# A change to a kernel

A Trainium2 kernel in raw Bass. Each change is traced through the code before it is run; then its result is given, and at the end why.

## The inputs

The reference program's inputs, by name, type and shape:

~~~text
x: float32 [4, 512, 128]
ctx_1024: float32 [4, 32, 128]
L0_xattn_Wq: float32 [128, 128]
L0_xattn_Wk: float32 [128, 128]
L0_xattn_Wv: float32 [128, 128]
L0_xattn_gru_wih: float32 [384, 128]
L0_xattn_gru_whh: float32 [384, 128]
L0_xattn_gru_bih: float32 [384]
L0_xattn_gru_bhh: float32 [384]
L0_xattn_slot_norm_w: float32 [128]
L0_xattn_input_norm_w: float32 [128]
L0_ffn_Wg: float32 [128, 8]
L0_ffn_W1: float32 [8, 128, 512]
L0_ffn_W2: float32 [8, 512, 128]
~~~

## The kernel

This version passes the check below. Parts that the changes do not touch are left out, as marked.

~~~python
import concourse.bass as bass
from concourse import mybir
from contextlib import ExitStack
def slot_attention_and_switch_ffn(
    nc: bass.Bass,
    x: bass.AP,
    ctx_in: bass.AP,
    Wq: bass.AP,
    Wk: bass.AP,
    Wv: bass.AP,
    wih: bass.AP,
    whh: bass.AP,
    bih: bass.AP,
    bhh: bass.AP,
    slot_w: bass.AP,
    input_w: bass.AP,
    Wg: bass.AP,
    W1: bass.AP,
    W2: bass.AP,
    out: bass.AP,
):
    f32 = mybir.dt.float32
    f32r = mybir.dt.float32r
    bf16 = mybir.dt.bfloat16
    ALU = mybir.AluOpType
    ACT = mybir.ActivationFunctionType
    AX = mybir.AxisListType.X
    P = 128
    B, N, D = x.shape
    M = ctx_in.shape[1]
    G3 = wih.shape[0]
    E = Wg.shape[1]
    H = W1.shape[2]
    CAP = N // E
    NG = 2
    BG = B // NG
    C = N // P
    CG = BG * C
    J = H // P
    NP = E // 2
    KG = BG * M
    NH = N // 2
    HS = [(hf, i) for hf in range(2) for i in range(BG)]
    SQ = 32
    NB = NH // SQ
    ITERS = 3
    HALVES = ITERS * NG
    EPS_RMS = 1e-6
    EPS_ATT = 1e-6
    EPS_LN = 1e-5
    SCALE = float(D) ** -0.5
    STEPS = NG * NP
    DROPPED = 1024.0
    ctx = ExitStack()
    with ctx:
        def sb(name, shape, dt=f32):
            return ctx.enter_context(nc.sbuf_tensor(name, shape, dt))
        def sem(name):
            return ctx.enter_context(nc.semaphore(name))
        def sems(name, n):
            return [sem(f"{name}{i}") for i in range(n)]
        x_tok = sb("x_tok", [P, B * C, D])
# ... lines 63 to 77 left out
        kvT = sb("kvT", [P, 2, B * M])
        Msc = sb("Msc", [P, B * M])
        VW = [sb(f"VW{g}", [P, G3]) for g in range(NG)]
        W1_t = sb("W1_t", [P, E, H])
# ... lines 82 to 85 left out
        mean_w = sb("mean_w", [P, M])
        fold = sb("fold", [P, P])
        tri = sb("tri", [P, P], bf16)
        ones_b = sb("ones_b", [P, P], bf16)
        slot_iota = sb("slot_iota", [P, N])
        pair_iota = sb("pair_iota", [P, NP])
        rev = sb("rev", [P, CG, E])
        mhalf = sb("mhalf", [P, B * C])
        stats = sb("stats", [P, B * C, 6])
# ... lines 95 to 99 left out
        rho_c = sb("rho_c", [P, 1])
        mse = [sb(f"mse{g}", [P, NB]) for g in range(NG)]
        rho = [sb(f"rho{g}", [P, NB]) for g in range(NG)]
        rhoT = [sb(f"rhoT{g}", [P, NH]) for g in range(NG)]
        sc = [sb(f"sc{g}", [P, NH]) for g in range(NG)]
        smax = [sb(f"smax{g}", [P, 1]) for g in range(NG)]
        nmax = [sb(f"nmax{g}", [P, 1]) for g in range(NG)]
        omax = [sb(f"omax{g}", [KG, 1]) for g in range(NG)]
        esum = [sb(f"esum{g}", [P, 1]) for g in range(NG)]
        einv = [sb(f"einv{g}", [P, 1]) for g in range(NG)]
        ex = sc
        denc = [sb(f"denc{g}", [P, NB]) for g in range(NG)]
        deni = [sb(f"deni{g}", [P, NB]) for g in range(NG)]
        attn = [sb(f"attn{g}", [P, NH]) for g in range(NG)]
        msT = attn
        r_b = sb("r_b", [P, B, N])
        z_b = sb("z_b", [P, B, N])
# ... lines 117 to 141 left out
        y_sb = sb("y_sb", [P, NP, BG, D])
        y_tok = sb("y_tok", [P, CG, D])
        row_of = sb("row_of", [P, CG], mybir.dt.uint32)
        y_rows = nc.dram_tensor("y_rows", [BG * E * CAP, D], f32)
        y_hi = sb("y_hi", [P, 2, B, D], f32r)
# ... lines 147 to 155 left out
        ps = ctx.enter_context(nc.psum_tensor("ps", [P, 8, N], f32))
        bank = [ps[:, i, :] for i in range(8)]
        gate_bank = [ps[:, 2 * i:2 * i + 2, :] for i in range(BG)]
        RV = [a[:, :, 0:NH] for a in gate_bank]
        HV = [a[:, :, NH:N] for a in gate_bank]
        ZV = [ps[:, 2 * (BG + i):2 * (BG + i) + 2, 0:NH] for i in range(BG)]
        sc_ps, ms_ps = bank[4][:, NH:N], bank[5][:, NH:N]
        sum_ps, den_ps = bank[6][:, NH:NH + 1], bank[7][:, NH:N]
        acc_bank = [bank[4], bank[5]]
        back2_bank = [bank[4], bank[5], bank[0], bank[1]]
        choice_bank = [bank[6], bank[0]]
        row_bank = [bank[4], bank[5]]
        disp_bank = [bank[2], bank[3], bank[0], bank[1]]
        x_bank = [bank[6], bank[7]]
        norm_bank = [ps[:, 6, :], ps[:, 7, :], ps[:, 6, :], None]
        late_x_bank = [bank[1], bank[0]]
        vw_bank = [bank[2], bank[3]]
        hid_bank = [bank[2], bank[3]]
        y_bank = [bank[6], bank[7]]
        back_bank = [bank[0], bank[1], bank[2], bank[3]]
        x_in = sems("x_in", B)
        ctx_in_s, wkv_in, wq_in, wih_in, whh_in = (sem(n) for n in ("ctx_ld", "wkv_ld", "wq_ld", "wih_ld", "whh_ld"))
        norms_in, bias_in, wg_in = sem("norms_ld"), sem("bias_ld"), sem("wg_ld")
        w1_in, w2_in = sem("w1_ld"), sem("w2_ld")
        out_done = sem("out_done")
        ysb, y_put, idx, y_zero = (sem(n) for n in ("ysb", "y_put", "idx", "y_zero"))
        y_got = sems("y_got", BG)
        pool_set, dve_set, fold_set = (sem(n) for n in ("pool_set", "dve_set", "fold_set"))
        xstat, xmv, xrstd, xnorm, xnT, hinit, xTp, xTc = (
            sem(n) for n in ("xstat", "xmv", "xrstd", "xnorm", "xnT", "hinit", "xTp", "xTc"))
        cssq, crho, cnorm, wtr, wtr_c, kv_p, kv_c, m_p, m_c, vw_p, vw_c, hb_set = (
            sem(n) for n in ("cssq", "crho", "cnorm", "wtr", "wtr_c", "kv_p", "kv_c", "m_p", "m_c", "vw_p", "vw_c", "hb_set"))
        names = ["h_ready", "sq", "ms", "msT", "mse", "rho", "rhoT", "smax", "nmax", "exp", "einv",
                 "den", "denT", "denc", "deni", "rdT", "attn", "omax", "fmx", "fold",
                 "rh", "xn", "zp", "tr", "hn", "hb", "q", "tz", "zh", "n", "c"]
        S = [{k: sem(f"{k}_{'AB'[g]}") for k in names} for g in range(NG)]
        x2T, x2P, x2st, x2mv, x2rs, x2nm, x2ln, x2c, xhi, xlv = (
            sem(n) for n in ("x2T", "x2P", "x2st", "x2mv", "x2rs", "x2nm", "x2ln", "x2c", "xhi", "xlv"))
        lgP, lmx, dl, gl, lx, ls, gt, fi, fm, mk, posP, pl = (
            sem(n) for n in ("lgP", "lmx", "dl", "gl", "lx", "ls", "gt", "fi", "fm", "mk", "posP", "pl"))
        dsp, xeP, xeC, srP, srC, cmb, hidP, hidC, yP, yh, yl, accP, accD, oTs, oTv, backP, go, fin = (
            sem(n) for n in ("dsp", "xeP", "xeC", "srP", "srC", "cmb", "hidP", "hidC", "yP", "yh", "yl",
                             "accP", "accD", "oTs", "oTv", "backP", "go", "fin"))
        block = ctx.enter_context(nc.Block())
        def batch(g, i):
            return BG * g + i
        def halves(a):
            return a.rearrange("p (f n) -> p f n", f=2)
        @block.sync
        def _(sp):
            def load_x(b):
                sp.dma_start(x_tok[:, b * C:(b + 1) * C, :],
                             x[b].rearrange("(c p) d -> p c d", p=P)).then_inc(x_in[b], 16)
            load_x(0)
            load_x(1)
            sp.dma_start(Wq_t[:, :], Wq).then_inc(wq_in, 16)
# ... lines 212 to 231 left out
        def _(pool):
            nc.gpsimd.memset(ident[:, :], 0.0).then_inc(pool_set, 1)
            nc.gpsimd.memset(tri[:, :], 1.0).then_inc(pool_set, 1)
            pool.wait_ge(pool_set, 2)
            nc.gpsimd.affine_select(out=ident[:, :], in_=ident[:, :], compare_op=ALU.not_equal, fill=1.0,
                                    base=0, pattern=[[-1, P]], channel_multiplier=1).then_inc(pool_set, 1)
            nc.gpsimd.affine_select(out=tri[:, :], in_=tri[:, :], compare_op=ALU.is_gt, fill=0.0,
                                    base=0, pattern=[[1, P]], channel_multiplier=-1).then_inc(pool_set, 1)
            nc.gpsimd.iota(slot_iota[:, :], [[1, N]], base=0, channel_multiplier=0,
                           allow_small_or_imprecise_dtypes=True).then_inc(pool_set, 1)
            nc.gpsimd.iota(pair_iota[:, :], [[P, NP]], base=0, channel_multiplier=1,
                           allow_small_or_imprecise_dtypes=True).then_inc(pool_set, 1)
            nc.gpsimd.iota(rev[:, :, :], [[0, CG], [-1, E]], base=E, channel_multiplier=0,
                           allow_small_or_imprecise_dtypes=True).then_inc(pool_set, 1)
            pool.wait_ge(pool_set, 4)
            for k in range(2):
                nc.gpsimd.tensor_copy(fold[:, k * KG:(k + 1) * KG], ident[:, 0:KG]).then_inc(fold_set, 1)
            pool.wait_ge(fold_set, 2)
            for k in range(2):
                nc.gpsimd.tensor_tensor(fold[:, k * KG:(k + 1) * KG], fold[:, k * KG:(k + 1) * KG],
                                        ident[:, KG:P], ALU.add).then_inc(fold_set, 1)
            pool.wait_ge(dve_set, 3)
            pool.wait_ge(cssq, 1)
            nc.gpsimd.tensor_scalar(rho_c[:, :], ssq[:, :], 1.0 / D, EPS_RMS, ALU.mult, ALU.add).then_inc(crho, 1)
            pool.wait_ge(crho, 1)
            nc.gpsimd.tensor_tensor(rho_c[:, :], rho_c[:, :], mhalf[:, 0:1], ALU.pow).then_inc(crho, 1)
            def x_rstd(b):
                cs = slice(b * C, (b + 1) * C)
                pool.wait_ge(xmv, (b + 1) * C)
                nc.gpsimd.tensor_scalar(rstd[:, cs], mv[:, cs, 1], 1.0, EPS_LN, ALU.mult, ALU.add).then_inc(xrstd, 1)
                pool.wait_ge(xrstd, 2 * b + 1)
                nc.gpsimd.tensor_tensor(rstd[:, cs], rstd[:, cs], mhalf[:, 0:C], ALU.pow).then_inc(xrstd, 1)
            x_rstd(0)
            x_rstd(1)
            def rho_step(g, t):
                s = S[g]
                pool.wait_ge(s["msT"], t + 1)
                nc.gpsimd.tensor_scalar(mse[g][:, :], msT[g][:, :].rearrange("p (j q) -> p j q", q=SQ)[:, :, 0],
                                        1.0, EPS_RMS, ALU.mult, ALU.add).then_inc(s["mse"], 1)
                pool.wait_ge(s["mse"], t + 1)
                nc.gpsimd.tensor_tensor(rho[g][:, :], mse[g][:, :], mhalf[:, 0:NB], ALU.pow).then_inc(s["rho"], 1)
            def x2_rstd(b):
                cs = slice(b * C, (b + 1) * C)
                pool.wait_ge(x2mv, (b + 1) * C)
                nc.gpsimd.tensor_scalar(rstd[:, cs], mv[:, cs, 1], 1.0, EPS_LN, ALU.mult, ALU.add).then_inc(x2rs, 1)
                pool.wait_ge(x2rs, 2 * b + 1)
                nc.gpsimd.tensor_tensor(rstd[:, cs], rstd[:, cs], mhalf[:, 0:C], ALU.pow).then_inc(x2rs, 1)
            x_rstd(2)
            rho_step(0, 0)
            x_rstd(3)
            for half in range(HALVES - 1):
                ot, og = divmod(half + 1, NG)
                rho_step(og, ot)
            for b in range(B):
                x2_rstd(b)
            nc.gpsimd.memset(y_tok[:, :, :], 0.0).then_inc(y_zero, 1)
            def fetch_rows(b):
                for n in range(b * C, (b + 1) * C):
                    nc.gpsimd.indirect_dma_start(
                        out=y_tok[:, n, :], out_offset=None, in_=y_rows.ap(),
                        in_offset=bass.IndirectOffsetOnAxis(ap=row_of[:, n:n + 1], axis=0),
                        bounds_check=BG * E * CAP - 1, oob_is_err=False).then_inc(y_got[b], 16)
            pool.wait_ge(y_zero, 1)
            pool.wait_ge(idx, BG)
            pool.wait_ge(y_put, 16 * NP)
            fetch_rows(0)
            fetch_rows(1)
        @block.scalar
        def _(act):
            act.dma_start(ctx_t[:, :], ctx_in.rearrange("b m d -> (b m) d")).then_inc(ctx_in_s, 16)
            act.dma_start(norm_rows[0:1, :], slot_w.rearrange("(a d) -> a d", d=D)).then_inc(norms_in, 16)
            act.dma_start(norm_rows[1:2, :], input_w.rearrange("(a d) -> a d", d=D)).then_inc(norms_in, 16)
            act.dma_start(Wk_t[:, :], Wk).then_inc(wkv_in, 16)
            act.dma_start(Wv_t[:, :], Wv).then_inc(wkv_in, 16)
            act.wait_ge(pool_set, 4)
            nc.scalar.activation(ident_r[:, :], ident[:, :], ACT.Copy)
            def x_out(b):
                act.wait_ge(xTp, b + 1)
                nc.scalar.activation(xT[:, b, :], (x_bank[b] if b < 2 else late_x_bank[b - 2])[:, :],
                                     ACT.Copy).then_inc(xTc, 1)
            x_out(0)
            x_out(1)
            act.wait_ge(wtr, 3)
            nc.scalar.activation(WkvT[:, :, :], bank[0][:, 0:2 * P].rearrange("p (a d) -> p a d", d=D),
                                 ACT.Copy).then_inc(wtr_c, 1)
# ... lines 317 to 323 left out
            def square(g, i, t):
                s, b = S[g], batch(g, i)
                act.wait_ge(s["h_ready"], BG * t + i + 1)
                nc.scalar.activation(h2[:, b, :], h[:, b, :], ACT.Square, scale=0.5).then_inc(s["sq"], 1)
            def first_slots(b):
                act.wait_ge(xnT, b + 1)
                if b < 3:
                    nc.scalar.activation(h[:, b, :], norm_bank[b], ACT.Copy, scale=2.0).then_inc(S[b // BG]["h_ready"], 1)
                else:
                    nc.scalar.activation(halves(h[:, b, :]), ZV[0], ACT.Copy, scale=2.0).then_inc(S[b // BG]["h_ready"], 1)
            def vw_out(g):
                act.wait_ge(vw_p, g + 1)
                nc.scalar.activation(VW[g][:, :], vw_bank[g][:, 0:G3], ACT.Copy).then_inc(vw_c, 1)
            def wih_out():
                act.wait_ge(wtr, 5)
                nc.scalar.activation(wihT[:, :], bank[2][:, 0:G3], ACT.Copy).then_inc(wtr_c, 1)
            def exps(g, t):
                s = S[g]
                act.wait_ge(s["nmax"], t + 1)
                nc.scalar.activation(ex[g][:, :], sc[g][:, :], ACT.Exp, bias=nmax[g][:, 0:1],
                                     accum_out=esum[g][:, 0:1]).then_inc(s["exp"], 1)
            def reset(g, i, t):
                s, b, k = S[g], batch(g, i), BG * t + i + 1
                act.wait_ge(s["rh"], k)
                nc.scalar.activation(halves(r_b[:, b, :]), RV[i], ACT.Tanh, bias=half_b[:, 0:1],
                                     scale=0.5).then_inc(s["tr"], 1)
            def bias_n(g, i, t):
                s, k = S[g], BG * t + i + 1
                act.wait_ge(s["hn"], k)
                nc.scalar.activation(HV[i], HV[i], ACT.Identity, bias=half_b[:, 2:3]).then_inc(s["hb"], 1)
            def update(g, i, t):
                s, b, k = S[g], batch(g, i), BG * t + BG - i
                act.wait_ge(s["zp"], k)
                nc.scalar.activation(halves(z_b[:, b, :]), ZV[i], ACT.Tanh, bias=half_b[:, 1:2],
                                     scale=0.5).then_inc(s["tz"], 1)
            def candidate(g, i, t):
                s, b, k = S[g], batch(g, i), BG * t + i + 1
                act.wait_ge(s["xn"], k)
                nc.scalar.activation(halves(n_b[:, b, :]), HV[i], ACT.Tanh, bias=cols[:, 2:3]).then_inc(s["n"], 1)
            def x2_out(b):
                cs = slice(b * C, (b + 1) * C)
                act.wait_ge(x2P, b + 1)
                nc.scalar.activation(x2_tok[:, cs, :], back2_bank[b][:, :].rearrange("p (c d) -> p c d", d=D),
                                     ACT.Copy).then_inc(x2c, 1)
            def x2_norm(b):
                act.wait_ge(x2nm, b + 1)
                for c in range(b * C, (b + 1) * C):
                    nc.scalar.activation(xln[:, c, :], x2_tok[:, c, :], ACT.Identity, bias=nmr[:, c:c + 1],
                                         scale=rstd[:, c:c + 1]).then_inc(x2ln, 1)
            def x_high(b):
                cs = slice(b * C, (b + 1) * C)
                act.wait_ge(x2ln, (b + 1) * C)
                nc.scalar.activation(x_hi[:, cs, :], xln[:, cs, :], ACT.Copy).then_inc(xhi, 1)
            def gate_exp(g):
                cs = slice(g * CG, (g + 1) * CG)
                act.wait_ge(gl, g + 1)
                nc.scalar.activation(lex[:, cs, :], lg[:, cs, :], ACT.Exp).then_inc(lx, 1)
            def dispatched_out(b):
                act.wait_ge(xeP, b + 1)
                nc.scalar.activation(xe[:, :, b, :], disp_bank[b][:, :].rearrange("p (e c) -> p e c", c=CAP),
                                     ACT.Copy).then_inc(xeC, 1)
            def rows_out(b):
                act.wait_ge(srP, b - BG + 1)
                nc.scalar.activation(srow[:, b, :], row_bank[b % BG][:, :], ACT.Copy).then_inc(srC, 1)
            def gelu_table():
                act.wait_ge(dve_set, 3)
                nc.scalar.activation(gelu_one[:, :], mhalf[:, 0:1], ACT.Gelu_apprx_tanh)
            wih_out()
            first_slots(0)
            square(0, 0, 0)
            first_slots(1)
            square(0, 1, 0)
            vw_out(0)
            vw_out(1)
            act.wait_ge(hb_set, 3)
            bias_n(0, 0, 0)
            first_slots(2)
            bias_n(0, 1, 0)
            exps(0, 0)
            square(1, 0, 0)
            first_slots(3)
            square(1, 1, 0)
            for half in range(HALVES - 1):
                t, g = divmod(half, NG)
                ot, og = divmod(half + 1, NG)
                reset(g, 0, t)
                reset(g, 1, t)
                update(g, 1, t)
                update(g, 0, t)
                candidate(g, 0, t)
                candidate(g, 1, t)
                exps(og, ot)
                bias_n(og, 0, ot)
                if t + 1 < ITERS:
                    square(g, 0, t + 1)
                    square(g, 1, t + 1)
                bias_n(og, 1, ot)
            t, g = ITERS - 1, NG - 1
            reset(g, 0, t)
            reset(g, 1, t)
            update(g, 1, t)
            update(g, 0, t)
# ... lines 426 to 439 left out
            def gelu(s):
                if s == 1:
                    act.wait_ge(x2T, B)
                if s >= 2:
                    act.wait_ge(yP, s - 1)
                for e in range(2):
                    act.wait_ge(hidP, 2 * s + e + 1)
                    nc.scalar.activation(hid[s % 2][:, e, :, :],
                                         hid_bank[e][:, :].rearrange("p (j s) -> p j s", j=J),
                                         ACT.Gelu_apprx_tanh).then_inc(hidC, 1)
            def y_out(s):
                act.wait_ge(yP, s + 1)
                nc.scalar.activation(y_sb[:, s, :, :],
                                     y_bank[s % 2][:, 0:BG * D].rearrange("p (b d) -> p b d", d=D),
                                     ACT.Copy).then_inc(ysb, 1)
            def y_high(s):
                act.wait_ge(yP, s + 1)
                if s >= NP + 2:
                    act.wait_ge(accP, s - NP - 1)
                nc.scalar.activation(y_hi[:, s % 2, 0:BG, :],
                                     y_bank[s % 2][:, 0:BG * D].rearrange("p (b d) -> p b d", d=D),
                                     ACT.Copy).then_inc(yh, 1)
            def summed_out(b):
                act.wait_ge(accD, b - BG + 1)
                nc.scalar.activation(oT[:, b, :], acc_bank[b % BG][:, :], ACT.Copy).then_inc(oTs, 1)
# ... lines 465 to 497 left out
        def _(dve):
# ... lines 499 to 507 left out
            def x_stats(b):
                dve.wait_ge(x_in[b], 16)
                for c in range(b * C, (b + 1) * C):
                    v.bn_stats(stats[:, c, :], x_tok[:, c, :]).then_inc(xstat, 1)
                for c in range(b * C, (b + 1) * C):
                    dve.wait_ge(xstat, c + 1)
                    v.bn_aggr(mv[:, c, :], stats[:, c, :]).then_inc(xmv, 1)
            def x_norm(b):
                dve.wait_ge(xrstd, 2 * b + 2)
                for c in range(b * C, (b + 1) * C):
                    v.tensor_scalar(xn_tok[:, c, :], x_tok[:, c, :], mv[:, c, 0:1], rstd[:, c:c + 1],
                                    ALU.subtract, ALU.mult).then_inc(xnorm, 1)
            x_stats(0)
            dve.wait_ge(crho, 2)
            v.tensor_scalar(ctx_n[:, :], ctx_t[:, :], rho_c[:, 0:1], None, ALU.mult).then_inc(cnorm, 1)
            dve.wait_ge(wtr, 1)
            v.tensor_copy(cols[:, 6:8], bank[1][:, 0:2]).then_inc(m_c, 1)
            x_stats(1)
            dve.wait_ge(m_c, 1)
            dve.wait_ge(wtr, 2)
            v.tensor_scalar(PnT[:, :], bank[3][:, 0:P], cols[:, 7:8], None, ALU.mult).then_inc(m_c, 1)
            x_norm(0)
            x_norm(1)
            dve.wait_ge(m_p, 1)
            v.tensor_scalar(Msc[:, :], bank[3][:, 0:B * M], cols[:, 6:7], 0.5 * SCALE, ALU.mult, ALU.mult).then_inc(m_c, 1)
            v.tensor_copy(Wg_c[:, :], bank[3][:, 256:256 + E]).then_inc(m_c, 1)
            def squares(g, t):
                dve.wait_ge(S[g]["ms"], t + 1)
                v.transpose(msT[g][:, :], ms_ps).then_inc(S[g]["msT"], 1)
            def spread_rho(g, t):
                s = S[g]
                dve.wait_ge(s["rho"], t + 1)
                v.transpose(rhoT[g][:, :].rearrange("p (j q) -> p j q", q=SQ),
                            rho[g][:, :].unsqueeze(2).broadcast_to([P, NB, SQ])).then_inc(s["rhoT"], 1)
            def scaled_scores(g, t):
                s = S[g]
                dve.wait_ge(s["rhoT"], t + 1)
                if g == 1:
                    dve.wait_ge(S[0]["tz"], BG * (t + 1))
                elif t > 0:
                    dve.wait_ge(S[1]["tz"], BG * t)
                v.tensor_tensor_reduce(out=sc[g][:, :], in0=sc_ps, in1=rhoT[g][:, :], scale=1.0,
                                       scalar=-3.0e38, op0=ALU.mult, op1=ALU.max,
                                       accum_out=smax[g][:, 0:1]).then_inc(s["smax"], 1)
            def maxima(g, t):
                s = S[g]
                dve.wait_ge(s["smax"], t + 1)
                v.tensor_scalar(omax[g][:, :], smax[g][KG:P, :], -1.0, None, ALU.mult).then_inc(s["omax"], 1)
                dve.wait_ge(s["omax"], t + 1)
                v.scalar_tensor_tensor(out=nmax[g][0:KG, :], in0=smax[g][0:KG, :], scalar=-1.0, in1=omax[g][:, :],
                                       op0=ALU.mult, op1=ALU.min).then_inc(s["fmx"], 1)
                dve.wait_ge(s["fmx"], t + 1)
                v.tensor_copy(nmax[g][KG:P, :], nmax[g][0:KG, :]).then_inc(s["nmax"], 1)
            def softmax_scale(g, t):
                s = S[g]
                dve.wait_ge(s["fold"], t + 1)
                v.reciprocal(einv[g][:, :], sum_ps).then_inc(s["einv"], 1)
            def inv_denominators(g, t):
                s = S[g]
                dve.wait_ge(s["den"], t + 1)
                v.transpose(msT[g][:, :], den_ps).then_inc(s["denT"], 1)
                dve.wait_ge(s["denT"], t + 1)
                v.tensor_scalar(denc[g][:, :], msT[g][:, :].rearrange("p (j q) -> p j q", q=SQ)[:, :, 0],
                                EPS_ATT, None, ALU.add).then_inc(s["denc"], 1)
                dve.wait_ge(s["denc"], t + 1)
                v.reciprocal(deni[g][:, :], denc[g][:, :]).then_inc(s["deni"], 1)
            def spread_inv(g, t):
                s = S[g]
                dve.wait_ge(s["deni"], t + 1)
                v.transpose(rhoT[g][:, :].rearrange("p (j q) -> p j q", q=SQ),
                            deni[g][:, :].unsqueeze(2).broadcast_to([P, NB, SQ])).then_inc(s["rdT"], 1)
            def attention(g, t):
                s = S[g]
                dve.wait_ge(s["rdT"], t + 1)
                v.scalar_tensor_tensor(out=attn[g][:, :], in0=ex[g][:, :], scalar=einv[g][:, 0:1],
                                       in1=rhoT[g][:, :], op0=ALU.mult, op1=ALU.mult).then_inc(s["attn"], 1)
            def reset_hn(g, i, t):
                s, b, k = S[g], batch(g, i), BG * t + i + 1
                dve.wait_ge(s["tr"], k)
                dve.wait_ge(s["hb"], k)
                v.scalar_tensor_tensor(out=HV[i], in0=halves(r_b[:, b, :]), scalar=1.0, in1=HV[i],
                                       op0=ALU.add, op1=ALU.mult).then_inc(s["q"], 1)
            def kept_slots(g, i, t):
                s, b, k = S[g], batch(g, i), BG * t + i + 1
                dve.wait_ge(s["tz"], BG * t + BG - i)
                v.scalar_tensor_tensor(out=d_b[:, b, :], in0=z_b[:, b, :], scalar=1.0, in1=h[:, b, :],
                                       op0=ALU.add, op1=ALU.mult).then_inc(s["zh"], 1)
            def weigh_n(g, i, t):
                s, b, k = S[g], batch(g, i), BG * t + i + 1
                dve.wait_ge(s["tz"], BG * t + BG - i)
                dve.wait_ge(s["n"], k)
                v.scalar_tensor_tensor(out=n_b[:, b, :], in0=z_b[:, b, :], scalar=-1.0, in1=n_b[:, b, :],
                                       op0=ALU.add, op1=ALU.mult).then_inc(s["c"], 1)
            def new_slots(g, i, t):
                s, b, k = S[g], batch(g, i), BG * t + i + 1
                dve.wait_ge(s["c"], k)
                dve.wait_ge(s["zh"], BG * t + BG - i)
                v.scalar_tensor_tensor(out=h[:, b, :], in0=d_b[:, b, :], scalar=0.5, in1=n_b[:, b, :],
                                       op0=ALU.mult, op1=ALU.subtract).then_inc(s["h_ready"], 1)
            def final_x(b):
                g, i = b // BG, b % BG
                dve.wait_ge(xTc, b + 1)
                dve.wait_ge(S[g]["h_ready"], BG * ITERS + i + 1)
                v.scalar_tensor_tensor(out=xT[:, b, :], in0=h[:, b, :], scalar=0.5, in1=xT[:, b, :],
                                       op0=ALU.mult, op1=ALU.add).then_inc(x2T, 1)
            def half_biases():
                dve.wait_ge(wtr_c, 3)
                v.tensor_tensor(half_b[:, 0:2], cols[:, 0:2], cols[:, 3:5], ALU.add).then_inc(hb_set, 1)
                dve.wait_ge(hb_set, 1)
                v.tensor_scalar(half_b[:, 0:2], half_b[:, 0:2], 0.5, None, ALU.mult).then_inc(hb_set, 1)
                v.tensor_scalar(half_b[:, 2:3], cols[:, 5:6], 0.5, None, ALU.mult).then_inc(hb_set, 1)
            def x2_stats(b):
                dve.wait_ge(x2c, b + 1)
                for c in range(b * C, (b + 1) * C):
                    v.bn_stats(stats[:, c, :], x2_tok[:, c, :]).then_inc(x2st, 1)
                for c in range(b * C, (b + 1) * C):
                    dve.wait_ge(x2st, c + 1)
                    v.bn_aggr(mv[:, c, :], stats[:, c, :]).then_inc(x2mv, 1)
            def x2_shift(b):
                cs = slice(b * C, (b + 1) * C)
                dve.wait_ge(x2rs, 2 * b + 2)
                v.scalar_tensor_tensor(out=nmr[:, cs], in0=mv[:, cs, 0], scalar=-1.0, in1=rstd[:, cs],
                                       op0=ALU.mult, op1=ALU.mult).then_inc(x2nm, 1)
            def x_low(b):
                cs = slice(b * C, (b + 1) * C)
                dve.wait_ge(xhi, b + 1)
                v.tensor_tensor(x_lo[:, cs, :], xln[:, cs, :], x_hi[:, cs, :].bitcast(f32),
                                ALU.subtract).then_inc(xlv, 1)
            def wide(a, cs):
                return a[:, cs].unsqueeze(2).broadcast_to([P, cs.stop - cs.start, E])
            def choices(g):
                return choice_bank[g][:, 0:CG * E].rearrange("p (c e) -> p c e", e=E)
            def choose(g):
                cs = slice(g * CG, (g + 1) * CG)
                dve.wait_ge(lgP, BG * (g + 1))
                v.reduce_max(lmax[:, cs], choices(g), AX).then_inc(lmx, 1)
# ... lines 644 to 652 left out
            def place(g):
                cs = slice(g * CG, (g + 1) * CG)
                dve.wait_ge(posP, g + 1)
                v.tensor_tensor(mpos[:, cs, :], choices(g), mask[:, cs, :], ALU.mult).then_inc(pl, 1)
                dve.wait_ge(pl, 6 * g + 1)
                v.reduce_sum(posr[:, cs], mpos[:, cs, :], AX).then_inc(pl, 1)
                dve.wait_ge(pl, 6 * g + 2)
                v.tensor_scalar(over[:, cs], posr[:, cs], float(CAP), DROPPED, ALU.is_ge, ALU.mult).then_inc(pl, 1)
                v.scalar_tensor_tensor(out=slot0[:, cs], in0=fmax[:, cs], scalar=-float(CAP), in1=posr[:, cs],
                                       op0=ALU.mult, op1=ALU.add).then_inc(pl, 1)
                dve.wait_ge(pl, 6 * g + 4)
                v.scalar_tensor_tensor(out=slot[:, cs], in0=slot0[:, cs], scalar=float(CAP * E), in1=over[:, cs],
                                       op0=ALU.add, op1=ALU.add).then_inc(pl, 1)
                dve.wait_ge(pl, 6 * g + 5)
                v.tensor_copy(slot_r[:, cs], slot[:, cs]).then_inc(pl, 1)
            def dispatch_hot(b):
                if b >= 2:
                    dve.wait_ge(xeP, b - 1)
                for c in range(C):
                    v.tensor_scalar(disp[:, b % 2, c, :], slot_iota[:, :], slot[:, b * C + c:b * C + c + 1], None,
                                    ALU.is_equal).then_inc(dsp, 1)
            def scale_logits(g):
                cs = slice(g * CG, (g + 1) * CG)
                dve.wait_ge(x2rs, 2 * BG * (g + 1))
                v.tensor_tensor(lg[:, cs, :], lg[:, cs, :], wide(rstd, cs), ALU.mult).then_inc(gl, 1)
            def gates(g):
                cs = slice(g * CG, (g + 1) * CG)
                dve.wait_ge(lx, g + 1)
                v.reduce_sum(lsum[:, cs], lex[:, cs, :], AX).then_inc(ls, 1)
                dve.wait_ge(ls, g + 1)
                v.reciprocal(gate[:, cs], lsum[:, cs]).then_inc(gt, 1)
# ... lines 684 to 696 left out
            squares(1, 0)
            for half in range(HALVES - 1):
                t, g = divmod(half, NG)
                ot, og = divmod(half + 1, NG)
                reset_hn(g, 0, t)
                reset_hn(g, 1, t)
# ... lines 703 to 739 left out
            new_slots(g, 1, t)
            final_x(3)
            gates(0)
            def combine_hot(s):
                g, k = divmod(s, NP)
                if k >= 2:
                    dve.wait_ge(accP, k - 1)
                for b in range(BG * g, BG * (g + 1)):
                    dve.wait_ge(srC, b - BG + 1)
                    v.tensor_scalar(comb[s % 2][:, b, :], srow[:, b, :], pair_iota[:, k:k + 1], None,
                                    ALU.is_equal).then_inc(cmb, 1)
            def y_low(s):
                dve.wait_ge(yh, s - NP + 1)
                if s >= NP + 2:
                    dve.wait_ge(accP, s - NP - 1)
                v.tensor_tensor(y_lo[:, s % 2, 0:BG, :],
                                y_bank[s % 2][:, 0:BG * D].rearrange("p (b d) -> p b d", d=D),
                                y_hi[:, s % 2, 0:BG, :].bitcast(f32), ALU.subtract).then_inc(yl, 1)
            def source_rows(i):
                cs = slice(i * C, (i + 1) * C)
                dve.wait_ge(pl, 5)
                v.tensor_scalar(row_of[:, cs], slot[:, cs], float(i * E * CAP), None, ALU.add).then_inc(idx, 1)
            def gated_rows(b):
                dve.wait_ge(y_got[b], 16 * C)
                for n in range(b * C, (b + 1) * C):
                    c = n - b * C
                    v.scalar_tensor_tensor(out=res[:, b, c * D:(c + 1) * D], in0=y_tok[:, n, :],
                                           scalar=gate[:, n:n + 1], in1=x2_tok[:, n, :],
                                           op0=ALU.mult, op1=ALU.add).then_inc(fin, 1)
            def gated_out(b):
                dve.wait_ge(backP, b - BG + 1)
                for c in range(C):
                    n = b * C + c
                    v.scalar_tensor_tensor(out=res[:, b, c * D:(c + 1) * D], in0=back_bank[b][:, c * D:(c + 1) * D],
                                           scalar=gate[:, n:n + 1], in1=x2_tok[:, n, :],
                                           op0=ALU.mult, op1=ALU.add).then_inc(fin, 1)
            source_rows(0)
            source_rows(1)
            x2_stats(2)
            x2_stats(3)
            choose(1)
            x2_shift(2)
            x2_shift(3)
            place(1)
            dispatch_hot(2)
            x_low(2)
            dispatch_hot(3)
            x_low(3)
            scale_logits(1)
            combine_hot(4)
# ... lines 790 to 808 left out
        def _(pe):
            mm = nc.tensor.matmul
            tr = nc.tensor.transpose
            def keep_clock(n, to=2):
                for _ in range(n):
                    mm(bank[to][:, 0:N], ones_b[:, :], ones_b[:, 0:1].broadcast_to([P, N]), start=True, stop=True)
            pe.wait_ge(dve_set, 2)
            keep_clock(7)
            pe.wait_ge(pool_set, 4)
            def x_T(b):
                pe.wait_ge(x_in[b], 16)
                if b == 2:
                    pe.wait_ge(S[1]["n"], BG * ITERS)
                to = x_bank[b] if b < 2 else late_x_bank[b - 2]
                for c in range(C):
                    last = tr(to[:, c * P:(c + 1) * P], x_tok[:, b * C + c, :], ident[:, :])
                last.then_inc(xTp, 1)
            def norm_T(b):
                if b < 2:
                    pe.wait_ge(xTc, b + 1)
                if b == 2:
                    pe.wait_ge(S[0]["h_ready"], 1)
                if b == 3:
                    pe.wait_ge(S[0]["smax"], 1)
                pe.wait_ge(xnorm, (b + 1) * C)
                for c in range(C):
                    to = norm_bank[b][:, c * P:(c + 1) * P] if b < 3 else ZV[0][:, c // 2, c % 2 * P:(c % 2 + 1) * P]
                    last = tr(to, xn_tok[:, b * C + c, :], ident[:, :])
                last.then_inc(xnT, 1)
# ... lines 838 to 856 left out
            pe.wait_ge(wtr_c, 1)
            mm(bank[0][:, 0:B * M], WkvT[:, 0, :], PnT[:, :], start=True, stop=True)
            mm(bank[0][:, B * M:2 * B * M], WkvT[:, 1, :], PnT[:, :], start=True, stop=True).then_inc(kv_p, 1)
            pe.wait_ge(wih_in, 16)
            for a in range(3):
# ... lines 862 to 864 left out
            pe.wait_ge(wg_in, 16)
            pe.wait_ge(dve_set, 4)
            pe.wait_ge(kv_c, 1)
            mm(bank[3][:, 0:B * M], Wq_t[:, :], kvT[:, 0, :], start=True, stop=True)
            mm(bank[3][:, 256:256 + E], center[:, :], Wg_t[:, :], start=True, stop=True).then_inc(m_p, 1)
            norm_T(0)
            def v_wih(g):
                if g == 0:
                    pe.wait_ge(wtr_c, 4)
                if g == 1:
                    pe.wait_ge(m_c, 4)
                for hf, i in HS:
                    b, p = batch(g, i), hf * KG + i * M
                    last = mm(vw_bank[g][p:p + M, 0:G3], kvT[:, 1, b * M:(b + 1) * M], wihT[:, :],
                              start=True, stop=True)
                last.then_inc(vw_p, 1)
            def scores(g, t):
                s = S[g]
                pe.wait_ge(s["h_ready"], BG * (t + 1))
                if t == 0 and g == 1:
                    pe.wait_ge(S[0]["smax"], 1)
                for hf, i in HS:
                    b, p = batch(g, i), hf * KG + i * M
                    mm(sc_ps[p:p + M, :], Msc[:, b * M:(b + 1) * M], h[:, b, hf * NH:(hf + 1) * NH],
                       start=True, stop=True)
            def mean_squares(g, t):
                s = S[g]
                pe.wait_ge(s["sq"], BG * (t + 1))
                if t == 0 and g == 1:
                    pe.wait_ge(S[0]["msT"], 1)
                for hf, i in HS:
                    b, p = batch(g, i), hf * KG + i * M
                    last = mm(ms_ps[p:p + M, :], mean_w[:, :], h2[:, b, hf * NH:(hf + 1) * NH],
                              start=True, stop=True)
                last.then_inc(s["ms"], 1)
            def exp_sums(g, t):
                s = S[g]
                pe.wait_ge(s["exp"], t + 1)
                if t == 0 and g == 0:
                    pe.wait_ge(S[1]["h_ready"], 1)
                mm(sum_ps, fold[:, :], esum[g][:, 0:1], start=False, stop=True,
                   skip_group_check=True).then_inc(s["fold"], 1)
            def denominators(g, t):
                s = S[g]
                pe.wait_ge(s["einv"], t + 1)
                for k in range(P // M):
                    rows = slice(k * M, (k + 1) * M)
                    last = mm(den_ps[rows, :], einv[g][rows, 0:1].broadcast_to([M, M]), ex[g][rows, :],
                              start=False, stop=True, skip_group_check=True)
                last.then_inc(s["den"], 1)
            def gate_free(g, i, t):
                if g == 1:
                    pe.wait_ge(S[0]["n"], BG * t + i + 1)
                elif t > 0:
                    pe.wait_ge(S[1]["n"], BG * (t - 1) + i + 1)
            def slots_r(g, i, t):
                s, b = S[g], batch(g, i)
                gate_free(g, i, t)
                pe.wait_ge(s["h_ready"], BG * t + i + 1)
                for hf in range(2):
                    mm(RV[i][:, hf, :], whhT[:, 0:P], h[:, b, hf * NH:(hf + 1) * NH], start=True, stop=False,
                       skip_group_check=True)
            def slots_n(g, i, t):
                s, b = S[g], batch(g, i)
                for hf in range(2):
                    last = mm(HV[i][:, hf, :], whhT[:, 2 * P:3 * P], h[:, b, hf * NH:(hf + 1) * NH], start=False,
                              stop=False, skip_group_check=True)
                last.then_inc(s["hn"], 1)
            def slots_z(g, i, t, parts=(0, 1)):
                s, b = S[g], batch(g, i)
                if i == 0:
                    if g == 0:
                        pe.wait_ge(S[1]["msT"], t + 1)
                    elif t + 1 < ITERS:
                        pe.wait_ge(S[0]["msT"], t + 2)
                elif g == 1:
                    pe.wait_ge(S[0]["tz"], BG * t + 1)
                elif t > 0:
                    pe.wait_ge(S[1]["tz"], BG * (t - 1) + 1)
                else:
                    pe.wait_ge(S[1]["h_ready"], 1)
                for hf in parts:
                    mm(ZV[i][:, hf, :], whhT[:, P:2 * P], h[:, b, hf * NH:(hf + 1) * NH], start=True, stop=False,
                       skip_group_check=True)
            def attn_gate(g, i, gate, to):
                b = batch(g, i)
                for hf in range(2):
                    p = hf * KG + i * M
                    last = mm(to[:, hf, :], VW[g][p:p + M, gate * P:(gate + 1) * P], attn[g][p:p + M, :],
                              start=False, stop=True, skip_group_check=True)
                return last
            def attn_r(g, t):
                pe.wait_ge(S[g]["attn"], t + 1)
                pe.wait_ge(S[g]["hb"], BG * (t + 1))
                for i in range(BG):
                    attn_gate(g, i, 0, RV[i]).then_inc(S[g]["rh"], 1)
            def attn_z(g, t):
                for i in reversed(range(BG)):
                    attn_gate(g, i, 1, ZV[i]).then_inc(S[g]["zp"], 1)
            def attn_n(g, t):
                pe.wait_ge(S[g]["q"], BG * (t + 1))
                for i in range(BG):
                    attn_gate(g, i, 2, HV[i]).then_inc(S[g]["xn"], 1)
            def x2_back(b):
                if b < 2:
                    pe.wait_ge(S[1]["tz"], BG * ITERS)
                pe.wait_ge(x2T, b + 1)
                for c in range(C):
                    last = tr(back2_bank[b][:, c * P:(c + 1) * P], xT[:, b, c * P:(c + 1) * P], ident[:, :])
                last.then_inc(x2P, 1)
            def logits(b):
                g, i = divmod(b, BG)
                if g == 0:
                    pe.wait_ge(S[1]["tz"], BG * ITERS)
                else:
                    pe.wait_ge(x2c, BG + 1)
                for c in range(C):
                    last = mm(choice_bank[g][:, (i * C + c) * E:(i * C + c + 1) * E], xT[:, b, c * P:(c + 1) * P],
                              Wg_c[:, :], start=True, stop=True)
                last.then_inc(lgP, 1)
            def positions(g):
                pe.wait_ge(mk, g + 1)
                to = choice_bank[g][:, 0:CG * E].rearrange("p (b c) -> p b c", b=BG)
                of = mask[:, g * CG:(g + 1) * CG, :].rearrange("p (b c) e -> p b (c e)", b=BG)
                for k in range(1, C):
                    mm(to[:, :, k * E:C * E], ones_b[:, :], of[:, :, 0:(C - k) * E], start=(k == 1),
                       stop=False, skip_group_check=True)
                mm(to, tri[:, :], of, start=False, stop=True, skip_group_check=True).then_inc(posP, 1)
            def slot_rows(b):
                g = b // BG
                pe.wait_ge(pl, 6 * g + 6)
                pe.wait_ge(x2c, BG)
                for c in range(C):
                    last = mm(row_bank[b % BG][:, c * P:(c + 1) * P],
                              slot_r[:, b * C + c:b * C + c + 1].broadcast_to([P, P]),
                              ident_r[:, :], start=True, stop=True)
                last.then_inc(srP, 1)
            def dispatch(b):
                if b < BG:
                    pe.wait_ge(S[1]["n"], BG * ITERS)
                else:
                    pe.wait_ge(x2c, B)
                for part in (x_hi, x_lo):
                    pe.wait_ge(xhi if part is x_hi else xlv, b + 1)
                    for c in range(C):
                        if part is x_hi:
                            pe.wait_ge(dsp, b * C + c + 1)
                        last = mm(disp_bank[b][:, :], part[:, b * C + c, :], disp[:, b % 2, c, :],
                                  start=(c == 0 and part is x_hi), stop=(c == C - 1 and part is x_lo))
                last.then_inc(xeP, 1)
            norm_T(1)
            v_wih(0)
            v_wih(1)
            pe.wait_ge(m_c, 3)
            scores(0, 0)
            mean_squares(0, 0)
            slots_r(0, 0, 0)
            slots_n(0, 0, 0)
            norm_T(2)
            pe.wait_ge(vw_c, NG)
            slots_r(0, 1, 0)
            slots_n(0, 1, 0)
            pe.wait_ge(fold_set, 4)
            slots_z(0, 1, 0, (0,))
            exp_sums(0, 0)
            slots_z(0, 1, 0, (1,))
            denominators(0, 0)
            norm_T(3)
            scores(1, 0)
            mean_squares(1, 0)
            for half in range(HALVES - 1):
                t, g = divmod(half, NG)
                ot, og = divmod(half + 1, NG)
                attn_r(g, t)
                slots_z(g, 0, t)
                attn_z(g, t)
                attn_n(g, t)
                slots_z(og, 1, ot)
                slots_r(og, 0, ot)
                slots_r(og, 1, ot)
                exp_sums(og, ot)
                slots_n(og, 0, ot)
                denominators(og, ot)
                slots_n(og, 1, ot)
                if t + 1 < ITERS:
                    scores(g, t + 1)
                    mean_squares(g, t + 1)
            t, g = ITERS - 1, NG - 1
            attn_r(g, t)
            slots_z(g, 0, t)
            attn_z(g, t)
            attn_n(g, t)
            x2_back(0)
            x2_back(1)
            logits(0)
            logits(1)
            x_T(2)
            x_T(3)
            keep_clock(2, to=7)
            positions(0)
# ... lines 1065 to 1067 left out
            def up(s):
                g, k = divmod(s, NP)
                for e in range(2):
                    ex_ = 2 * k + e
                    n = 2 * s + e
                    if n >= 2:
                        pe.wait_ge(hidC, n - 1)
                    rhs = xe[:, ex_, BG * g:BG * (g + 1), :].rearrange("p b c -> p (b c)")
                    for j in range(J):
                        last = mm(hid_bank[e][:, j * BG * CAP:(j + 1) * BG * CAP],
                                  W1_t[:, ex_, j * P:(j + 1) * P], rhs, start=True, stop=True)
                    last.then_inc(hidP, 1)
            def down(s):
# ... lines 1081 to 1086 left out
                for i in range(BG):
                    for j in range(J):
                        for e in range(2):
                            last = mm(y_bank[s % 2][e * CAP:(e + 1) * CAP, i * D:(i + 1) * D],
                                      hid[s % 2][:, e, j, i * CAP:(i + 1) * CAP], W2_t[:, 2 * k + e, j, :],
                                      start=(j == 0), stop=(j == J - 1))
                last.then_inc(yP, 1)
            def combine(s):
                g, k = divmod(s, NP)
                pe.wait_ge(yl, k + 1)
                for i in range(BG):
                    pe.wait_ge(cmb, BG * k + i + 1)
                    for part in (y_hi, y_lo):
                        last = mm(acc_bank[i][:, :], part[:, s % 2, i, :], comb[s % 2][:, BG * g + i, :],
                                  start=(k == 0 and part is y_hi), stop=(k == NP - 1 and part is y_lo))
                    if k == NP - 1:
                        last.then_inc(accD, 1)
                    elif i == BG - 1:
                        last.then_inc(accP, 1)
            def back(b):
                if b == B - 1:
                    pe.wait_ge(oTv, 1)
                else:
                    pe.wait_ge(oTs, b - BG + 1)
                for c in range(C):
                    last = tr(back_bank[b][:, c * P:(c + 1) * P], oT[:, b, c * P:(c + 1) * P], ident[:, :])
                last.then_inc(backP, 1)
# ... lines 1114 to 1148 left out
_INS = ["x", "ctx_1024", "L0_xattn_Wq", "L0_xattn_Wk", "L0_xattn_Wv", "L0_xattn_gru_wih", "L0_xattn_gru_whh",
        "L0_xattn_gru_bih", "L0_xattn_gru_bhh", "L0_xattn_slot_norm_w", "L0_xattn_input_norm_w",
        "L0_ffn_Wg", "L0_ffn_W1", "L0_ffn_W2"]
def kernel(**inputs):
# ... lines 1153 to 1155 left out
    from concourse.bass_utils import run_bass_kernel_spmd as _run
    nc = _bacc.Bacc("TRN2", target_bir_lowering=False, num_devices=1)
    arrays, args = {}, []
    for name in _INS:
        a = _np.ascontiguousarray(inputs[name])
        arrays[f"in_{name}_dram"] = a
        args.append(nc.dram_tensor(f"in_{name}_dram", a.shape, _mybir.dt.from_np(a.dtype), kind="ExternalInput").ap())
    shape = tuple(inputs["x"].shape)
    args.append(nc.dram_tensor("out_0_dram", shape, _mybir.dt.float32, kind="ExternalOutput").ap())
# ... lines 1165 to 1168 left out
~~~

## The check

Each version is built for the chip and then run in the instruction-level simulator with its race detector on. The run must end, and the outputs must be finite and agree with the reference within bounds. A version can fail by a data race, a semaphore race, a deadlock, NaN or inf, wrong values, a read of memory that it has not written, or a refusal by the build. The simulator fills memory that was never written with NaN and refuses most reads of bytes that still belong to an earlier tile.

## Change 1, to the kernel above

~~~diff
--- before.py
+++ after.py
@@ -179,13 +179,13 @@
         w1_in, w2_in = sem("w1_ld"), sem("w2_ld")
         out_done = sem("out_done")
         ysb, y_put, idx, y_zero = (sem(n) for n in ("ysb", "y_put", "idx", "y_zero"))
-        y_got = sems("y_got", BG)
+        y_got = sems("y_got", CG)
         pool_set, dve_set, fold_set = (sem(n) for n in ("pool_set", "dve_set", "fold_set"))
         xstat, xmv, xrstd, xnorm, xnT, hinit, xTp, xTc = (
             sem(n) for n in ("xstat", "xmv", "xrstd", "xnorm", "xnT", "hinit", "xTp", "xTc"))
         cssq, crho, cnorm, wtr, wtr_c, kv_p, kv_c, m_p, m_c, vw_p, vw_c, hb_set = (
             sem(n) for n in ("cssq", "crho", "cnorm", "wtr", "wtr_c", "kv_p", "kv_c", "m_p", "m_c", "vw_p", "vw_c", "hb_set"))
-        names = ["h_ready", "sq", "ms", "msT", "mse", "rho", "rhoT", "smax", "nmax", "exp", "einv",
+        names = ["h_ready", "sq", "scP", "ms", "msT", "mse", "rho", "rhoT", "smax", "nmax", "exp", "einv",
                  "den", "denT", "denc", "deni", "rdT", "attn", "omax", "fmx", "fold",
                  "rh", "xn", "zp", "tr", "hn", "hb", "q", "tz", "zh", "n", "c"]
         S = [{k: sem(f"{k}_{'AB'[g]}") for k in names} for g in range(NG)]
@@ -287,10 +287,12 @@
             nc.gpsimd.memset(y_tok[:, :, :], 0.0).then_inc(y_zero, 1)
             def fetch_rows(b):
                 for n in range(b * C, (b + 1) * C):
+                    if n >= 2:
+                        pool.wait_ge(y_got[n - 2], 16)
                     nc.gpsimd.indirect_dma_start(
                         out=y_tok[:, n, :], out_offset=None, in_=y_rows.ap(),
                         in_offset=bass.IndirectOffsetOnAxis(ap=row_of[:, n:n + 1], axis=0),
-                        bounds_check=BG * E * CAP - 1, oob_is_err=False).then_inc(y_got[b], 16)
+                        bounds_check=BG * E * CAP - 1, oob_is_err=False).then_inc(y_got[n], 16)
             pool.wait_ge(y_zero, 1)
             pool.wait_ge(idx, BG)
             pool.wait_ge(y_put, 16 * NP)
@@ -354,6 +356,8 @@
             def update(g, i, t):
                 s, b, k = S[g], batch(g, i), BG * t + BG - i
                 act.wait_ge(s["zp"], k)
+                if (g, i, t) == (0, 0, 0):
+                    act.wait_ge(S[1]["scP"], 1)
                 nc.scalar.activation(halves(z_b[:, b, :]), ZV[i], ACT.Tanh, bias=half_b[:, 1:2],
                                      scale=0.5).then_inc(s["tz"], 1)
             def candidate(g, i, t):
@@ -398,8 +402,8 @@
             act.wait_ge(hb_set, 3)
             bias_n(0, 0, 0)
             first_slots(2)
+            exps(0, 0)
             bias_n(0, 1, 0)
-            exps(0, 0)
             square(1, 0, 0)
             first_slots(3)
             square(1, 1, 0)
@@ -542,6 +546,7 @@
             def scaled_scores(g, t):
                 s = S[g]
                 dve.wait_ge(s["rhoT"], t + 1)
+                dve.wait_ge(s["scP"], t + 1)
                 if g == 1:
                     dve.wait_ge(S[0]["tz"], BG * (t + 1))
                 elif t > 0:
@@ -760,9 +765,9 @@
                 dve.wait_ge(pl, 5)
                 v.tensor_scalar(row_of[:, cs], slot[:, cs], float(i * E * CAP), None, ALU.add).then_inc(idx, 1)
             def gated_rows(b):
-                dve.wait_ge(y_got[b], 16 * C)
                 for n in range(b * C, (b + 1) * C):
                     c = n - b * C
+                    dve.wait_ge(y_got[n], 16)
                     v.scalar_tensor_tensor(out=res[:, b, c * D:(c + 1) * D], in0=y_tok[:, n, :],
                                            scalar=gate[:, n:n + 1], in1=x2_tok[:, n, :],
                                            op0=ALU.mult, op1=ALU.add).then_inc(fin, 1)
@@ -885,8 +890,9 @@
                     pe.wait_ge(S[0]["smax"], 1)
                 for hf, i in HS:
                     b, p = batch(g, i), hf * KG + i * M
-                    mm(sc_ps[p:p + M, :], Msc[:, b * M:(b + 1) * M], h[:, b, hf * NH:(hf + 1) * NH],
-                       start=True, stop=True)
+                    last = mm(sc_ps[p:p + M, :], Msc[:, b * M:(b + 1) * M], h[:, b, hf * NH:(hf + 1) * NH],
+                              start=True, stop=True)
+                last.then_inc(s["scP"], 1)
             def mean_squares(g, t):
                 s = S[g]
                 pe.wait_ge(s["sq"], BG * (t + 1))
@@ -910,7 +916,7 @@
                 for k in range(P // M):
                     rows = slice(k * M, (k + 1) * M)
                     last = mm(den_ps[rows, :], einv[g][rows, 0:1].broadcast_to([M, M]), ex[g][rows, :],
-                              start=False, stop=True, skip_group_check=True)
+                              start=(g == 0 and t == 0), stop=True, skip_group_check=True)
                 last.then_inc(s["den"], 1)
             def gate_free(g, i, t):
                 if g == 1:
@@ -1027,10 +1033,9 @@
             pe.wait_ge(fold_set, 4)
             slots_z(0, 1, 0, (0,))
             exp_sums(0, 0)
+            norm_T(3)
+            denominators(0, 0)
             slots_z(0, 1, 0, (1,))
-            denominators(0, 0)
-            norm_T(3)
-            scores(1, 0)
             mean_squares(1, 0)
             for half in range(HALVES - 1):
                 t, g = divmod(half, NG)
@@ -1038,6 +1043,8 @@
                 attn_r(g, t)
                 slots_z(g, 0, t)
                 attn_z(g, t)
+                if half == 0:
+                    scores(1, 0)
                 attn_n(g, t)
                 slots_z(og, 1, ot)
                 slots_r(og, 0, ot)
~~~

### Trace

1. Hunks in order.
- `y_got` grows from BG to CG semaphores, and `names` gains `scP`.
- `fetch_rows`: each gather waits on `y_got[n - 2]` and increments `y_got[n]`.
- `update`: a wait on `S[1]["scP"]` for (0,0,0), which reads ZV[0], banks 4 and 5.
- ACT prologue: `exps(0, 0)` now precedes `bias_n(0, 1, 0)`.
- `scaled_scores`: a wait on `scP`.
- `gated_rows`: a wait per n.
- `scores`: the last matmul increments `scP`.
- `denominators`: `start=(g == 0 and t == 0)`, bank 7.
- PE prologue: after `exp_sums(0, 0)` come `norm_T(3)`, `denominators(0, 0)`, `slots_z(0, 1, 0, (1,))` and `mean_squares(1, 0)`. `scores(1, 0)` moves into half 0, after `attn_z`.

2. Geometry. A `ps` of [P, 8, N] f32 with N = 512 makes one index one 2 KiB bank. NH = 256. KG = 64 with `ident[:, KG:P]` folded onto 0:KG, BG = 2, M = 32, C = 4, CG = 8. RV and HV of i = 0 are in banks 0 and 1, those of i = 1 in banks 2 and 3. ZV[0] is banks 4 and 5, columns 0:256. ZV[1] is banks 6 and 7, columns 0:256. `sc_ps` is bank 4 columns 256:512, `ms_ps` the same of bank 5, `sum_ps` bank 6 column 256, `den_ps` bank 7 columns 256:512.

3. Gathers. `fetch_rows(0)` and `(1)` cover n = 0..7, so `y_got[7]` is the last index of 8. n = 0 and 1 wait for nothing new; n = 2 waits `y_got[0]` ≥ 16; n = 7 waits `y_got[5]`. Each semaphore has one DMA of 16, and `gated_rows` waits for the full 16 of its own n before reading `y_tok[:, n, :]`. A full count means the data landed, so this part holds. Semaphores grow by 6 + 2; the printed lists come to roughly 150.

4. `scP` values. Each `scores(g, t)` adds 1 per group, on the last of four matmuls, and matmuls complete in order. The DVE wait is t + 1: first trip 1, t = 1 wants 2, t = 2 wants 3. The calls are one per (g, t): two initial ones and `scores(g, t + 1)` in halves 0..3, giving 3 per group. The counts match.

5. Does moving `scores(1, 0)` break ZV[0]? In half 0 the PE does `slots_z(0, 0, 0)` with start=True in banks 4 and 5, then `attn_z(0, 0)` accumulates, then `scores` with start=True clears bank 4's bits. The ZV[0] sum is already complete and data is not cleared. ACT's read of ZV[0] waits for `scP_B` ≥ 1, so bank 4 is not written under it. `scaled_scores(1, 0)` waits for `scP_B` and `tz_A` ≥ 2, so DVE reads bank 4 after ACT. `attn_n` then writes HV in banks 0 to 3. Nothing collides here.

6. Can that order hang? `scores(1, 0)` needs `h_ready_B` ≥ 2 and `smax_A` ≥ 1. Both come earlier: `first_slots(2)` and `(3)`, whose `norm_T(3)` is ahead on the PE. `slots_z(0, 0, 0)` needs `msT_B` ≥ 1, which comes from `mean_squares(1, 0)`, also ahead. `update(0, 0, 0)` waits only for `scP_B`, which needs nothing of `tz_A`. No cycle.

7. ACT swap: `exps(0, 0)` waits `nmax_A` ≥ 1, a DVE result from `sc_ps` and `rhoT`. It does not depend on `bias_n(0, 1, 0)`. `exp_sums` waits `exp_A` and `h_ready_B` ≥ 1, and `first_slots(2)` is still before `exps`. This closes.

8. `norm_T(3)` now precedes `denominators(0, 0)` and waits `xnorm` ≥ 16. If DVE placed `x_norm(3)` after `inv_denominators(0, 0)`, a cycle would form. That DVE order is in the left-out lines 684 to 696, so this stays undecided. Its writes, banks 4 and 5, follow `smax_A`, which follows the DVE reads of both `sc_ps` and `ms_ps`.

9. `denominators(0, 0)` with start=True: k = 0..3 write rows 0:32, 32:64, 64:96 and 96:128, one quadrant each. The Trainium skill's PSUM page gives the clear as bank × written quadrants, so no k disturbs another. The later `slots_z` clear of bank 7 leaves the finished `den_ps` data in place. The values are sound, and for t > 0 the preceding `slots_z(og, 1, ot)` clears bits as before.

10. Who uses bank 7 after `den` fires? The increment is on the k = 3 matmul: `last.then_inc(s["den"], 1)`. DVE then runs `dve.wait_ge(s["den"], t + 1)` and `v.transpose(msT[g][:, :], den_ps)`, reading bank 7, all 128 partitions. The next PE instruction is now `slots_z(0, 1, 0, (1,))`, i.e. `mm(ZV[1][:, 1, :], ...)`, writing bank 7 columns 0:256 on all 128 partitions. Is there a wait between them?

11. In `slots_z` with i = 1, g = 0, t = 0 the branch is the last: `pe.wait_ge(S[1]["h_ready"], 1)`. That value was already required by `exp_sums(0, 0)`. It says nothing of `denT_A`. In the other direction, DVE waits only for `den_A` ≥ 1, fired before this matmul. Could a DVE wait on later PE work cover it? The first printed such wait is `squares(1, 0)` on `ms_B`. But `reset_hn(0, 0, 0)` needs `tr_A`, hence `rh_A`, hence `attn_A`, so `inv_denominators(0, 0)` must lie before the loop, and it also has to precede what `squares(1, 0)` precedes: that call directly heads the loop. So it comes before `squares(1, 0)`, and `ms_B` cannot protect it.

12. Before the change, part 1 of `slots_z` came ahead of `denominators`. The next PE use of bank 7 was `attn_z(0, 0)`, behind `attn_A` ≥ 1 and thus behind `denT_A`. In the loop, `slots_z(og, 1, ot)` also precedes `denominators`, so only the prologue is exposed.

13. Disjoint columns do not help. The Trainium skill's PSUM page says a TensorE write and a VectorE read in one bank × quadrant at once raise a collision, even at disjoint columns. The matmul streams 256 fp32 columns right after `den` fires, the same moment that releases the transpose, so overlap is close to certain.

14. Weighing. The per-row gathers, `scP` and the start flag hold. The possible cycle in step 8 rests on unseen lines. The bank 7 pair, PE write against DVE read of `den_ps`, is unordered on every schedule. The forecast is a PSUM bank conflict, reported as a data race.

Verdict before the run: it fails with a data race (chance of passing: 9 in 100).

### Result

The version failed with a data race.

~~~text
PsumBankConflict: PSUM bank conflict (core 0): DVE READ(ps) and the earlier PE WRITE(ps) both use PSUM bank 7, partitions 0-31, and nothing orders them: the earlier instruction is PE instruction #80 and engine DVE is only synchronized with PE instructions through #79.
Prior Instruction I-1201 :  PE Matmult wait:S[h_ready_B]>=1 out=[dt.float32@ps_set+3584:[[4096, 128], [1, 256]]] in=[dt.float32@h_set+768:[[2048, 128], [1, 256]], dt.float32@whhT_set+128:[[384, 128], [1, 128]]] start_tensor_calc=True stop_tensor_calc=False tile_size=(128, 128) tile_position=(0, 0) 
Current Instruction I-599 : DVE StreamTranspose wait:S[den_A]>=1 out=[dt.float32@attn0_set:[[256, 128], [1, 256]]] in=[dt.float32@ps_set+3840:[[4096, 128], [1, 256]]]  update:S[denT_A]++1
~~~

## Trying a fix

Step 10 found this fault. PE instruction #80, the matmul at `ps_set+3584`, is `slots_z(0, 1, 0, (1,))`; the DVE transpose at `ps_set+3840` waits only for `den_A` >= 1, covering PE through #79. A repair must hold #80 until `denT_A` >= 1; moving it earlier would let the new start flag clear its bits.

~~~diff
--- before.py
+++ after.py
@@ -1036,4 +1036,5 @@
             norm_T(3)
             denominators(0, 0)
+            pe.wait_ge(S[0]["denT"], 1)
             slots_z(0, 1, 0, (1,))
             mean_squares(1, 0)
~~~

The transpose increments `denT_A` on completion, so the bank 7 write now follows the read. The new risk is a deadlock, but the transpose needs only `den_A`, which fires earlier on PE, and the message shows DVE reaching it after `norm_T(3)`. The next increment of `denT_A` follows a later `den_A`, so the count is safe. A fault in the moved `scores(1, 0)` or the gathers could still have been hidden, though steps 3 to 6 argue against one. Chance of passing: 86 in 100.

The patched version passed the check.

The pass confirms that `pe.wait_ge(S[0]["denT"], 1)` orders the pair without a deadlock; the patched version was not run on a chip. It cures the fault. It gives up the overlap of the transpose with part 1 and later PE work; no run tested the other hunks alone. "A repair must hold #80" is too strong: part 1 ahead of `denominators(0, 0)`, with `start=False` there, is ordered by `den_A` too.

## Why change 1 failed

The rule is the one that the Trainium skill's PSUM page gives: two engines in one bank × quadrant at once collide, at disjoint columns too. Before the change, part 1 preceded `denominators(0, 0)`, and the next PE write to bank 7, in `attn_z(0, 0)`, sat behind `attn_A`. A chip would be harmed whenever the two overlap, with error status 1004 and mostly wrong data in the read (not run).

The trace in hindsight. Steps 10 and 11 decided it, with step 12 naming what had protected bank 7. Step 6 is false in "`update(0, 0, 0)` waits only for `scP_B`": it also runs `act.wait_ge(s["zp"], k)` with k = 0 + 2 − 0 = 2. That comes from `attn_z(0, 0)`, ahead of `scores(1, 0)` on PE, so the absence of a cycle stands. Step 8 left a possible hang open because lines were left out; the patched version keeps `norm_T(3)` before `denominators(0, 0)` and ends, so the simulator finds no cycle there. Step 13's "close to certain" overlap is a guess about timing; the checker needs only the missing order.

To carry over. When matmuls are moved past one whose semaphore releases another engine's PSUM read, list every later write to that bank in a quadrant that the read touches, other columns included, and find what orders each, directly or through other engines, behind the read's own completion, or ahead of the read by a wait of the reader.
